# A change to a kernel

A Trainium2 kernel in Tile for eight cores. Each change is traced through the code before it is run; then its result is given, and at the end why.

## The inputs

From the reference program:

~~~python
kernel_name = 'mk_audio_tower_d1_tok_audfeat1024_r4_6f4d16'
~~~

The reference program's inputs, by name, type and shape, before any split over the cores:

~~~text
x: bfloat16 [8, 750, 256]
L0_tok_conv_w: bfloat16 [256, 256, 2]
L0_tok_conv_b: bfloat16 [256]
L0_tok_ln_gamma: bfloat16 [256]
L0_tok_ln_beta: bfloat16 [256]
L0_attn_Wq: bfloat16 [1024, 256]
L0_attn_Wk: bfloat16 [256, 256]
L0_attn_Wv: bfloat16 [256, 256]
L0_attn_Wo: bfloat16 [256, 1024]
L0_ffn_wg1: bfloat16 [256, 64]
L0_ffn_bg1: bfloat16 [64]
L0_ffn_wg2: bfloat16 [64, 8]
L0_ffn_w_in: bfloat16 [8, 256, 512]
L0_ffn_w_out: bfloat16 [8, 512, 256]
~~~

## The kernel

This version passes the check below.

~~~python
import concourse.bass as bass
from concourse import mybir
F32 = mybir.dt.float32
BF16 = mybir.dt.bfloat16
F16 = mybir.dt.float16
ACT = mybir.ActivationFunctionType
ALU = mybir.AluOpType
AX = mybir.AxisListType
NT = 3
L = 750
S = 375
D = 256
NE = 8
EPS = 1e-5
LAST = S - 2 * 128
def input_shard_spec():
    return {"x": (("core_a", "core_b", "hbm"), None, None)}
def kernel(tc, ins, outs):
    nc = tc.nc
    pe, dve, act, pool, sp = nc.tensor, nc.vector, nc.scalar, nc.gpsimd, nc.sync
    out = outs[0]
    with (
        tc.tile_pool(name="const", bufs=1) as const,
        tc.tile_pool(name="wk", bufs=2) as wk,
        tc.tile_pool(name="att", bufs=3) as att,
        tc.tile_pool(name="psS", bufs=2, space=bass.MemoryType.PSUM) as psS,
        tc.tile_pool(name="psT", bufs=2, space=bass.MemoryType.PSUM) as psT,
        tc.tile_pool(name="psM", bufs=2, space=bass.MemoryType.PSUM) as psM,
    ):
        def ct(shape, dt, name):
            return const.tile(shape, dt, name=name)
        x_sb = ct([128, NT, 512], BF16, "x_sb")
        dve.memset(x_sb[:, 2, :], 0.0)
        xv = ins["x"].rearrange("a (t k) c -> (a t) (k c)", k=2)
        sp.dma_start(out=x_sb[:, 0, :], in_=xv[0:128])
        cw_sb = ct([128, 2, 512], BF16, "cw_sb")
        act.dma_start(out=cw_sb[:], in_=ins["L0_tok_conv_w"].rearrange("(h p) i k -> p h (i k)", p=128))
        sp.dma_start(out=x_sb[:, 1, :], in_=xv[128:256])
        sp.dma_start(out=x_sb[0:LAST, 2, :], in_=xv[256:S])
        gam = ct([128, D], BF16, "gam")
        bet = ct([128, D], BF16, "bet")
        cb = ct([128, D], BF16, "cb")
        pool.dma_start(out=cb[:], in_=ins["L0_tok_conv_b"][:].partition_broadcast(128))
        pool.dma_start(out=gam[:], in_=ins["L0_tok_ln_gamma"][:].partition_broadcast(128))
        pool.dma_start(out=bet[:], in_=ins["L0_tok_ln_beta"][:].partition_broadcast(128))
        wq_sb = ct([128, 8, D], BF16, "wq_sb")
        wqv = ins["L0_attn_Wq"].rearrange("(x u j d) c -> u x d j c", x=2, u=2, j=4, d=64)
        for u in range(2):
            for xx in range(2):
                act.dma_start(out=wq_sb[u * 64:(u + 1) * 64, xx * 4:(xx + 1) * 4, :], in_=wqv[u, xx])
        wk_sb = ct([128, 2, D], BF16, "wk_sb")
        act.dma_start(out=wk_sb[:], in_=ins["L0_attn_Wk"].rearrange("(h p) c -> p h c", p=128))
        wv_sb = ct([128, 2, D], BF16, "wv_sb")
        act.dma_start(out=wv_sb[:], in_=ins["L0_attn_Wv"].rearrange("(h p) c -> p h c", p=128))
        wo_sb = ct([128, 2, 1024], BF16, "wo_sb")
        sp.dma_start(out=wo_sb[:], in_=ins["L0_attn_Wo"].rearrange("(h p) c -> p h c", p=128))
        wg1 = ct([128, 2, 64], BF16, "wg1")
        sp.dma_start(out=wg1[:], in_=ins["L0_ffn_wg1"].rearrange("(k p) g -> p k g", p=128))
        bg1b = ct([64, 1], BF16, "bg1b")
        sp.dma_start(out=bg1b[:], in_=ins["L0_ffn_bg1"].rearrange("(g o) -> g o", o=1))
        wg2b = ct([64, NE], BF16, "wg2b")
        sp.dma_start(out=wg2b[:], in_=ins["L0_ffn_wg2"][:, :])
        win = ct([128, NE, 2, 512], BF16, "win")
        wout = ct([128, NE, 4, D], BF16, "wout")
        for e in range(NE):
            sp.dma_start(out=win[:, e], in_=ins["L0_ffn_w_in"][e].rearrange("(k p) f -> p k f", p=128))
            sp.dma_start(out=wout[:, e], in_=ins["L0_ffn_w_out"][e].rearrange("(f p) d -> p f d", p=128))
        idb = ct([128, 128], BF16, "idb")
        idh = ct([128, 128], F16, "idh")
        cmask = ct([128, 128], F16, "cmask")
        emask = ct([128, 128], F16, "emask")
        for t in (idb, idh):
            dve.memset(t[:], 0.0)
            pool.affine_select(out=t[:], in_=t[:], compare_op=ALU.not_equal, fill=1.0, base=0,
                               pattern=[[-1, 128]], channel_multiplier=1)
        dve.memset(cmask[:], 0.0)
        pool.affine_select(out=cmask[:], in_=cmask[:], compare_op=ALU.is_ge, fill=-100.0, base=0,
                           pattern=[[-1, 128]], channel_multiplier=1)
        dve.memset(emask[:], 0.0)
        pool.affine_select(out=emask[:], in_=emask[:], compare_op=ALU.is_gt, fill=-100.0, base=0,
                           pattern=[[1, 128]], channel_multiplier=-1)
        nhalf = ct([128, 1], F32, "nhalf")
        dve.memset(nhalf[:], -0.5)
        econ = ct([128, NE], F32, "econ")
        dve.memset(econ[:], 2.718281828459045)
        bg1 = ct([64, 1], F32, "bg1")
        pool.tensor_copy(out=bg1[:], in_=bg1b[:])
        wg2 = ct([64, NE], F32, "wg2")
        pool.tensor_copy(out=wg2[:], in_=wg2b[:])
        def transposes(blocks, dst, copy):
            pt = psT.tile([128, 8, 128], BF16, name="pt")
            for k, b in enumerate(blocks):
                pe.transpose(pt[:, k, :], b, idb[:])
            copy(out=dst, in_=pt[:, 0:len(blocks), :])
        cwT = ct([128, 4, D], BF16, "cwT")
        cwv = cw_sb[:].rearrange("p h (i k) -> p h k i", k=2)
        transposes([cwv[:, h, j // 2, (j % 2) * 128:(j % 2 + 1) * 128] for j in range(4) for h in range(2)],
                   cwT[:].rearrange("p j (h o) -> p (j h) o", h=2), dve.tensor_copy)
        xT = ct([128, 4, NT, 128], BF16, "xT")
        xs = ct([128, NT, D], F32, "xs")
        h_sb = ct([128, NT, D], F32, "h_sb")
        xnT = ct([128, 2, NT, 128], BF16, "xnT")
        def rstd_of(mv, name):
            ve = wk.tile([128, 1], F32, name=name + "v")
            pool.tensor_scalar(out=ve[:], in0=mv[:, 1:2], scalar1=EPS, scalar2=None, op0=ALU.add)
            r = wk.tile([128, 1], F32, name=name + "r")
            pool.tensor_tensor(out=r[:], in0=ve[:], in1=nhalf[:], op=ALU.pow)
            return r
        def norm(src, dst, name):
            st = wk.tile([128, 6], F32, name=name + "st")
            dve.bn_stats(out=st[:], in_=src)
            mv = wk.tile([128, 2], F32, name=name + "mv")
            dve.bn_aggr(out=mv[:], in_=st[:])
            r = rstd_of(mv, name)
            dve.tensor_scalar(out=dst, in0=src, scalar1=mv[:, 0:1], scalar2=r[:], op0=ALU.subtract, op1=ALU.mult)
        for i in range(NT):
            transposes([x_sb[:, i, j * 128:(j + 1) * 128] for j in range(4)], xT[:, :, i, :], act.copy)
            pool.tensor_tensor(out=xs[:, i, :], in0=x_sb[:, i, 0:256], in1=x_sb[:, i, 256:512], op=ALU.add)
            dve.scalar_tensor_tensor(out=xs[:, i, :], in0=xs[:, i, :], scalar=0.5, in1=cb[:], op0=ALU.mult, op1=ALU.add)
            ps = psM.tile([128, 512], F32, name="m")
            for j in range(4):
                pe.matmul(ps[:, 0:D], lhsT=xT[:, j, i, :], rhs=cwT[:, j, :], start=(j == 0), stop=(j == 3))
            y = wk.tile([128, D], F32, name="y")
            dve.tensor_tensor(out=y[:], in0=ps[:, 0:D], in1=xs[:, i, :], op=ALU.add)
            yn = wk.tile([128, D], F32, name="yn")
            norm(y[:], yn[:], "n0")
            dve.tensor_tensor(out=yn[:], in0=yn[:], in1=gam[:], op=ALU.mult)
            dve.tensor_tensor(out=h_sb[:, i, :], in0=yn[:], in1=bet[:], op=ALU.add)
            xn = wk.tile([128, D], BF16, name="xn")
            norm(h_sb[:, i, :], xn[:], "n1")
            transposes([xn[:, 0:128], xn[:, 128:256]], xnT[:, :, i, :], act.copy)
        wqT = ct([128, 2, 8, 128], BF16, "wqT")
        for kc in range(2):
            transposes([wq_sb[:, m, kc * 128:(kc + 1) * 128] for m in range(8)], wqT[:, kc], dve.tensor_copy)
        wkvT = ct([128, 2, 512], BF16, "wkvT")
        transposes([w[:, hh, kc * 128:(kc + 1) * 128] for kc in range(2) for w in (wk_sb, wv_sb) for hh in range(2)],
                   wkvT[:].rearrange("p k (m c) -> p (k m) c", m=4), dve.tensor_copy)
        woT = ct([128, 8, D], BF16, "woT")
        for ch in range(2):
            transposes([wo_sb[:, ch, m * 128:(m + 1) * 128] for m in range(8)],
                       woT[:, :, ch * 128:(ch + 1) * 128], dve.tensor_copy)
        QT = ct([128, 8, NT, 128], BF16, "QT")
        KT = ct([128, 2, NT, 128], BF16, "KT")
        V = ct([128, NT, 4, 65], BF16, "V")
        dve.memset(V[:], 1.0)
        xa = xnT[:].rearrange("p k t n -> p k (t n)")
        for xx in range(2):
            ps = psM.tile([128, 512], F32, name="m")
            for kc in range(2):
                pe.matmul(ps[:, 0:384], lhsT=wkvT[:, kc, xx * 128:(xx + 1) * 128], rhs=xa[:, kc, :], start=(kc == 0), stop=(kc == 1))
            dve.tensor_copy(out=KT[:, xx].rearrange("p t n -> p (t n)"), in_=ps[:, 0:384])
        for i in range(NT):
            ps = psM.tile([128, 512], F32, name="m")
            for kc in range(2):
                pe.matmul(ps[:, 0:D], lhsT=xnT[:, kc, i, :], rhs=wkvT[:, kc, 256:512], start=(kc == 0), stop=(kc == 1))
            dve.tensor_copy(out=V[:, i, :, 0:64], in_=ps[:, 0:D].rearrange("p (g d) -> p g d", g=4))
        for m in range(8):
            ps = psM.tile([128, 512], F32, name="m")
            for kc in range(2):
                pe.matmul(ps[:, 0:384], lhsT=wqT[:, kc, m, :], rhs=xa[:, kc, :], start=(kc == 0), stop=(kc == 1))
            (act.copy if m % 2 else dve.tensor_copy)(out=QT[:, m].rearrange("p t n -> p (t n)"), in_=ps[:, 0:384])
        SC = 1.0 / 8.0 / 30.0
        O_sb = [ct([128, 16, 64], BF16, "O%d" % i) for i in range(NT)]
        def attention(i):
            K = (i + 1) * 128
            nj = 4 >> i
            if i == 2:
                nj = 1
            nh = 2 * nj
            KA = KT[:].rearrange("p x t n -> p x (t n)")
            for xx in range(2):
                for j0 in range(0, 4, nj):
                    s = psS.tile([128, 2, 512], F32, name="s")
                    for jj in range(nj):
                        for u in range(2):
                            pe.matmul(s[:, u, jj * K:(jj + 1) * K],
                                      lhsT=QT[u * 64:(u + 1) * 64, xx * 4 + j0 + jj, i, :],
                                      rhs=KA[u * 64:(u + 1) * 64, xx, 0:K], start=True, stop=True)
                    t = att.tile([128, nh, K], F16, name="t%d" % i)
                    tu = t[:].rearrange("p (u j) k -> p u (j k)", u=2)
                    act.activation(out=tu, in_=s[:, :, 0:nj * K], func=ACT.Tanh, scale=SC)
                    pool.tensor_tensor(out=t[:, :, K - 128:K], in0=t[:, :, K - 128:K],
                                       in1=cmask[:].unsqueeze(1).to_broadcast([128, nh, 128]), op=ALU.add)
                    if i == 2:
                        pool.tensor_tensor(out=t[:, :, 0:128], in0=t[:, :, 0:128],
                                           in1=emask[:].unsqueeze(1).to_broadcast([128, nh, 128]), op=ALU.add)
                    f1 = att.tile([128, nh, K // 2], F16, name="f1%d" % i)
                    dve.tensor_tensor(out=f1[:], in0=t[:, :, 0:K // 2], in1=t[:, :, K // 2:K], op=ALU.max)
                    f2 = att.tile([128, nh, K // 4], F16, name="f2%d" % i)
                    dve.tensor_tensor(out=f2[:], in0=f1[:, :, 0:K // 4], in1=f1[:, :, K // 4:K // 2], op=ALU.max)
                    mx = att.tile([128, nh], F32, name="mx%d" % i)
                    dve.tensor_reduce(out=mx[:], in_=f2[:], axis=AX.X, op=ALU.max)
                    nm = att.tile([128, nh], F32, name="nm%d" % i)
                    dve.tensor_scalar(out=nm[:], in0=mx[:], scalar1=-30.0, scalar2=None, op0=ALU.mult)
                    p = att.tile([128, nh, K], F16, name="p%d" % i)
                    for hh in range(nh):
                        act.activation(out=p[:, hh, :], in_=t[:, hh, :], func=ACT.Exp, scale=30.0, bias=nm[:, hh:hh + 1])
                    nb = i + 1
                    pt = psT.tile([128, 8, 128], F16, name="pt")
                    for hh in range(nh):
                        for b in range(nb):
                            pe.transpose(pt[:, hh * nb + b, :], p[:, hh, b * 128:(b + 1) * 128], idh[:])
                    pT = att.tile([128, 8, 128], F16, name="pT")
                    dve.tensor_copy(out=pT[:, 0:nh * nb, :], in_=pt[:, 0:nh * nb, :])
                    for u in range(2):
                        o = psM.tile([128, 512], F32, name="m")
                        ov = o[:, 0:nj * 65].rearrange("p (j d) -> p j d", j=nj)
                        for jj in range(nj):
                            hh = u * nj + jj
                            for b in range(nb):
                                pe.matmul(ov[:, jj, :], lhsT=pT[:, hh * nb + b, :], rhs=V[:, b, 2 * xx + u, :],
                                          start=(b == 0), stop=(b == nb - 1))
                        rc = att.tile([128, nj, 1], F32, name="rc%d" % i)
                        dve.reciprocal(out=rc[:], in_=ov[:, :, 64:65])
                        h0 = 4 * (2 * xx + u) + j0
                        dve.tensor_tensor(out=O_sb[i][:, h0:h0 + nj, :], in0=ov[:, :, 0:64],
                                          in1=rc[:].to_broadcast([128, nj, 64]), op=ALU.mult)
        h2 = ct([128, NT, D], F32, "h2")
        x2T = ct([128, NT, 2, 128], BF16, "x2T")
        gates = ct([128, NT, NE], F32, "gates")
        def project(i):
            of = O_sb[i][:].rearrange("p h d -> p (h d)")
            oT = wk.tile([128, 8, 128], BF16, name="oT")
            transposes([of[:, m * 128:(m + 1) * 128] for m in range(8)], oT[:], dve.tensor_copy)
            ps = psM.tile([128, 512], F32, name="m")
            for m in range(8):
                pe.matmul(ps[:, 0:D], lhsT=oT[:, m, :], rhs=woT[:, m, :], start=(m == 0), stop=(m == 7))
            dve.tensor_tensor(out=h2[:, i, :], in0=ps[:, 0:D], in1=h_sb[:, i, :], op=ALU.add)
            xn2 = wk.tile([128, D], BF16, name="xn2")
            norm(h2[:, i, :], xn2[:], "n2")
            transposes([xn2[:, 0:128], xn2[:, 128:256]], x2T[:, i], dve.tensor_copy)
        def route(i):
            ps = psM.tile([128, 512], F32, name="m")
            for kc in range(2):
                pe.matmul(ps[0:64, 0:128], lhsT=wg1[:, kc, :], rhs=x2T[:, i, kc, :], start=(kc == 0), stop=(kc == 1))
            gT = wk.tile([64, 128], F32, name="gT")
            act.activation(out=gT[:], in_=ps[0:64, 0:128], func=ACT.Gelu, bias=bg1[:], scale=1.0)
            lp = psM.tile([128, 512], F32, name="m")
            pe.matmul(lp[:, 0:NE], lhsT=gT[:], rhs=wg2[:], start=True, stop=True)
            lg = wk.tile([128, NE], F32, name="lg")
            dve.tensor_copy(out=lg[:], in_=lp[:, 0:NE])
            mx = wk.tile([128, 8], F32, name="mx8")
            dve.max(out=mx[:], in_=lg[:])
            dl = wk.tile([128, NE], F32, name="dl")
            dve.tensor_scalar(out=dl[:], in0=lg[:], scalar1=mx[:, 0:1], scalar2=None, op0=ALU.subtract)
            ex = wk.tile([128, NE], F32, name="ex")
            pool.tensor_tensor(out=ex[:], in0=econ[:], in1=dl[:], op=ALU.pow)
            sm = wk.tile([128, 1], F32, name="sm")
            dve.tensor_reduce(out=sm[:], in_=ex[:], axis=AX.X, op=ALU.add)
            rs = wk.tile([128, 1], F32, name="rs")
            dve.reciprocal(out=rs[:], in_=sm[:])
            sel = wk.tile([128, NE], F32, name="sel")
            dve.tensor_scalar(out=sel[:], in0=lg[:], scalar1=mx[:, 1:2], scalar2=rs[:], op0=ALU.is_ge, op1=ALU.mult)
            dve.tensor_tensor(out=gates[:, i, :], in0=ex[:], in1=sel[:], op=ALU.mult)
        ob = [ct([128, D], BF16, "ob%d" % i) for i in range(NT)]
        def moe(i):
            acc = h2[:, i, :]
            for e0 in range(0, NE, 2):
                hp = psS.tile([128, 2, 512], F32, name="s")
                for ee in range(2):
                    for f in range(4):
                        for kc in range(2):
                            pe.matmul(hp[:, ee, f * 128:(f + 1) * 128], lhsT=win[:, e0 + ee, kc, f * 128:(f + 1) * 128],
                                      rhs=x2T[:, i, kc, :], start=(kc == 0), stop=(kc == 1))
                hT = att.tile([128, 2, 4, 128], BF16, name="hT")
                act.activation(out=hT[:].rearrange("p e f n -> p e (f n)"), in_=hp[:], func=ACT.Gelu)
                op = psM.tile([128, 512], F32, name="m")
                for ee in range(2):
                    for f in range(4):
                        pe.matmul(op[:, ee * D:(ee + 1) * D], lhsT=hT[:, ee, f, :], rhs=wout[:, e0 + ee, f, :],
                                  start=(f == 0), stop=(f == 3))
                for ee in range(2):
                    e = e0 + ee
                    if e == NE - 1:
                        dst = ob[i][:]
                    else:
                        nacc = wk.tile([128, D], F32, name="acc")
                        dst = nacc[:]
                    dve.scalar_tensor_tensor(out=dst, in0=op[:, ee * D:(ee + 1) * D], scalar=gates[:, i, e:e + 1],
                                             in1=acc, op0=ALU.mult, op1=ALU.add)
                    acc = dst
        ev = [ct([128, 8, D], BF16, "ev%d" % i) for i in range(NT)]
        for i in range(NT):
            attention(i)
            project(i)
        with tc.collective(replica_groups=[list(range(8))], shared_outs=[e[:] for e in ev], sems=NT) as cc:
            for i in range(NT):
                route(i)
                moe(i)
                inc = cc.remote_dma_broadcast_einops(ev[i][:], ob[i][:], remote_sem=cc.sems[i], repeat="R p f -> S p R f")
                cc.wait_inc(cc.sems[i], inc, acquire=[ev[i][:]])
                n = 128 if i < 2 else LAST
                sp.dma_start(out=out[:, i * 128:i * 128 + n, :].rearrange("r p f -> p r f"), in_=ev[i][0:n])
~~~

## The check

Each version is built for the chip and then run in the instruction-level simulator with its race detector on. The run must end, and the outputs must be finite and agree with the reference within bounds. A version can fail by a data race, a semaphore race, a deadlock, NaN or inf, wrong values, a read of memory that it has not written, or a refusal by the build. The simulator fills memory that was never written with NaN and refuses most reads of bytes that still belong to an earlier tile. Tile gives a tile its slot at its first write; tiles of one tag take their slots in the order in which the code first writes them, while other ready work may be reordered; a deadlock over slots is found when the kernel is built.

## Change 1, to the kernel above

~~~diff
--- before.py
+++ after.py
@@ -21,203 +21,224 @@
     out = outs[0]
     with (
         tc.tile_pool(name="const", bufs=1) as const,
-        tc.tile_pool(name="wk", bufs=2) as wk,
-        tc.tile_pool(name="att", bufs=3) as att,
+        tc.tile_pool(name="wk", bufs=3) as wk,
+        tc.tile_pool(name="att", bufs=4) as att,
         tc.tile_pool(name="psS", bufs=2, space=bass.MemoryType.PSUM) as psS,
         tc.tile_pool(name="psT", bufs=2, space=bass.MemoryType.PSUM) as psT,
         tc.tile_pool(name="psM", bufs=2, space=bass.MemoryType.PSUM) as psM,
     ):
         def ct(shape, dt, name):
             return const.tile(shape, dt, name=name)
+        idb = ct([128, 128], BF16, "idb")
+        idl = ct([128, 128], BF16, "idl")
+        idh = ct([128, 128], F16, "idh")
+        for t, v in ((idb, 1.0), (idl, 0.5), (idh, 1.0)):
+            dve.memset(t[:], 0.0)
+            pool.affine_select(out=t[:], in_=t[:], compare_op=ALU.not_equal, fill=v, base=0,
+                               pattern=[[-1, 128]], channel_multiplier=1)
         x_sb = ct([128, NT, 512], BF16, "x_sb")
+        cw_sb = ct([128, 2, 512], BF16, "cw_sb")
+        cb0 = ct([128, D], BF16, "cb0")
+        on0 = ct([128, 128], BF16, "on0")
         dve.memset(x_sb[:, 2, :], 0.0)
-        xv = ins["x"].rearrange("a (t k) c -> (a t) (k c)", k=2)
-        sp.dma_start(out=x_sb[:, 0, :], in_=xv[0:128])
-        cw_sb = ct([128, 2, 512], BF16, "cw_sb")
-        act.dma_start(out=cw_sb[:], in_=ins["L0_tok_conv_w"].rearrange("(h p) i k -> p h (i k)", p=128))
-        sp.dma_start(out=x_sb[:, 1, :], in_=xv[128:256])
-        sp.dma_start(out=x_sb[0:LAST, 2, :], in_=xv[256:S])
-        gam = ct([128, D], BF16, "gam")
-        bet = ct([128, D], BF16, "bet")
-        cb = ct([128, D], BF16, "cb")
-        pool.dma_start(out=cb[:], in_=ins["L0_tok_conv_b"][:].partition_broadcast(128))
-        pool.dma_start(out=gam[:], in_=ins["L0_tok_ln_gamma"][:].partition_broadcast(128))
-        pool.dma_start(out=bet[:], in_=ins["L0_tok_ln_beta"][:].partition_broadcast(128))
-        wq_sb = ct([128, 8, D], BF16, "wq_sb")
-        wqv = ins["L0_attn_Wq"].rearrange("(x u j d) c -> u x d j c", x=2, u=2, j=4, d=64)
-        for u in range(2):
-            for xx in range(2):
-                act.dma_start(out=wq_sb[u * 64:(u + 1) * 64, xx * 4:(xx + 1) * 4, :], in_=wqv[u, xx])
-        wk_sb = ct([128, 2, D], BF16, "wk_sb")
-        act.dma_start(out=wk_sb[:], in_=ins["L0_attn_Wk"].rearrange("(h p) c -> p h c", p=128))
-        wv_sb = ct([128, 2, D], BF16, "wv_sb")
-        act.dma_start(out=wv_sb[:], in_=ins["L0_attn_Wv"].rearrange("(h p) c -> p h c", p=128))
-        wo_sb = ct([128, 2, 1024], BF16, "wo_sb")
-        sp.dma_start(out=wo_sb[:], in_=ins["L0_attn_Wo"].rearrange("(h p) c -> p h c", p=128))
-        wg1 = ct([128, 2, 64], BF16, "wg1")
-        sp.dma_start(out=wg1[:], in_=ins["L0_ffn_wg1"].rearrange("(k p) g -> p k g", p=128))
-        bg1b = ct([64, 1], BF16, "bg1b")
-        sp.dma_start(out=bg1b[:], in_=ins["L0_ffn_bg1"].rearrange("(g o) -> g o", o=1))
-        wg2b = ct([64, NE], BF16, "wg2b")
-        sp.dma_start(out=wg2b[:], in_=ins["L0_ffn_wg2"][:, :])
-        win = ct([128, NE, 2, 512], BF16, "win")
-        wout = ct([128, NE, 4, D], BF16, "wout")
-        for e in range(NE):
-            sp.dma_start(out=win[:, e], in_=ins["L0_ffn_w_in"][e].rearrange("(k p) f -> p k f", p=128))
-            sp.dma_start(out=wout[:, e], in_=ins["L0_ffn_w_out"][e].rearrange("(f p) d -> p f d", p=128))
-        idb = ct([128, 128], BF16, "idb")
-        idh = ct([128, 128], F16, "idh")
-        cmask = ct([128, 128], F16, "cmask")
-        emask = ct([128, 128], F16, "emask")
-        for t in (idb, idh):
-            dve.memset(t[:], 0.0)
-            pool.affine_select(out=t[:], in_=t[:], compare_op=ALU.not_equal, fill=1.0, base=0,
-                               pattern=[[-1, 128]], channel_multiplier=1)
-        dve.memset(cmask[:], 0.0)
-        pool.affine_select(out=cmask[:], in_=cmask[:], compare_op=ALU.is_ge, fill=-100.0, base=0,
-                           pattern=[[-1, 128]], channel_multiplier=1)
-        dve.memset(emask[:], 0.0)
-        pool.affine_select(out=emask[:], in_=emask[:], compare_op=ALU.is_gt, fill=-100.0, base=0,
-                           pattern=[[1, 128]], channel_multiplier=-1)
+        dve.memset(cb0[:], 0.0)
+        dve.memset(on0[:], 1.0)
         nhalf = ct([128, 1], F32, "nhalf")
         dve.memset(nhalf[:], -0.5)
         econ = ct([128, NE], F32, "econ")
         dve.memset(econ[:], 2.718281828459045)
+        xv = ins["x"].rearrange("a (t k) c -> (a t) (k c)", k=2)
+        gam = ct([128, D], BF16, "gam")
+        bet = ct([128, D], BF16, "bet")
+        wq_sb = ct([128, 8, D], BF16, "wq_sb")
+        wk_sb = ct([128, 2, D], BF16, "wk_sb")
+        wv_sb = ct([128, 2, D], BF16, "wv_sb")
+        wo_sb = ct([128, 2, 1024], BF16, "wo_sb")
+        wg1 = ct([128, 2, 64], BF16, "wg1")
+        bg1b = ct([64, 1], BF16, "bg1b")
+        wg2b = ct([64, NE], BF16, "wg2b")
+        win = ct([128, NE, 2, 512], BF16, "win")
+        wout = ct([128, NE, 4, D], BF16, "wout")
+        sp.dma_start(out=x_sb[:, 0, :], in_=xv[0:128])
+        act.dma_start(out=cw_sb[:], in_=ins["L0_tok_conv_w"].rearrange("(h p) i k -> p h (i k)", p=128))
+        sp.dma_start(out=x_sb[:, 1, :], in_=xv[128:256])
+        sp.dma_start(out=x_sb[0:LAST, 2, :], in_=xv[256:S])
+        act.dma_start(out=cb0[0:1, :], in_=ins["L0_tok_conv_b"].rearrange("(a c) -> a c", a=1))
+        sp.dma_start(out=wq_sb[:], in_=ins["L0_attn_Wq"].rearrange("(m p) c -> p m c", p=128))
+        sp.dma_start(out=gam[:], in_=ins["L0_tok_ln_gamma"][:].partition_broadcast(128))
+        sp.dma_start(out=bet[:], in_=ins["L0_tok_ln_beta"][:].partition_broadcast(128))
+        sp.dma_start(out=wk_sb[:], in_=ins["L0_attn_Wk"].rearrange("(h p) c -> p h c", p=128))
+        sp.dma_start(out=wv_sb[:], in_=ins["L0_attn_Wv"].rearrange("(h p) c -> p h c", p=128))
+        sp.dma_start(out=wo_sb[:], in_=ins["L0_attn_Wo"].rearrange("(h p) c -> p h c", p=128))
+        sp.dma_start(out=wg1[:], in_=ins["L0_ffn_wg1"].rearrange("(k p) g -> p k g", p=128))
+        sp.dma_start(out=bg1b[:], in_=ins["L0_ffn_bg1"].rearrange("(g o) -> g o", o=1))
+        sp.dma_start(out=wg2b[:], in_=ins["L0_ffn_wg2"][:, :])
+        for e in range(0, NE, 2):
+            for ee in range(2):
+                sp.dma_start(out=win[:, e + ee], in_=ins["L0_ffn_w_in"][e + ee].rearrange("(k p) f -> p k f", p=128))
+            for ee in range(2):
+                sp.dma_start(out=wout[:, e + ee], in_=ins["L0_ffn_w_out"][e + ee].rearrange("(f p) d -> p f d", p=128))
         bg1 = ct([64, 1], F32, "bg1")
-        pool.tensor_copy(out=bg1[:], in_=bg1b[:])
         wg2 = ct([64, NE], F32, "wg2")
-        pool.tensor_copy(out=wg2[:], in_=wg2b[:])
-        def transposes(blocks, dst, copy):
+        def transposes(blocks, dst, copy, dt=BF16, ident=None):
             pt = psT.tile([128, 8, 128], BF16, name="pt")
             for k, b in enumerate(blocks):
                 pe.transpose(pt[:, k, :], b, idb[:])
             copy(out=dst, in_=pt[:, 0:len(blocks), :])
         cwT = ct([128, 4, D], BF16, "cwT")
         cwv = cw_sb[:].rearrange("p h (i k) -> p h k i", k=2)
+        xT = ct([128, NT, 4, 128], BF16, "xT")
+        h_sb = ct([128, NT, D], F32, "h_sb")
+        xnT = ct([128, NT, 2, 128], BF16, "xnT")
+        def xpose_x(i, copy):
+            transposes([x_sb[:, i, j * 128:(j + 1) * 128] for j in range(4)], xT[:, i], copy)
+        xpose_x(0, dve.tensor_copy)
         transposes([cwv[:, h, j // 2, (j % 2) * 128:(j % 2 + 1) * 128] for j in range(4) for h in range(2)],
                    cwT[:].rearrange("p j (h o) -> p (j h) o", h=2), dve.tensor_copy)
-        xT = ct([128, 4, NT, 128], BF16, "xT")
-        xs = ct([128, NT, D], F32, "xs")
-        h_sb = ct([128, NT, D], F32, "h_sb")
-        xnT = ct([128, 2, NT, 128], BF16, "xnT")
-        def rstd_of(mv, name):
+        xpose_x(1, act.copy)
+        xpose_x(2, act.copy)
+        def stats(src, name):
+            st = wk.tile([128, 6], F32, name=name + "st")
+            dve.bn_stats(out=st[:], in_=src)
+            mv = wk.tile([128, 2], F32, name=name + "mv")
+            dve.bn_aggr(out=mv[:], in_=st[:])
             ve = wk.tile([128, 1], F32, name=name + "v")
             pool.tensor_scalar(out=ve[:], in0=mv[:, 1:2], scalar1=EPS, scalar2=None, op0=ALU.add)
             r = wk.tile([128, 1], F32, name=name + "r")
             pool.tensor_tensor(out=r[:], in0=ve[:], in1=nhalf[:], op=ALU.pow)
-            return r
-        def norm(src, dst, name):
-            st = wk.tile([128, 6], F32, name=name + "st")
-            dve.bn_stats(out=st[:], in_=src)
-            mv = wk.tile([128, 2], F32, name=name + "mv")
-            dve.bn_aggr(out=mv[:], in_=st[:])
-            r = rstd_of(mv, name)
-            dve.tensor_scalar(out=dst, in0=src, scalar1=mv[:, 0:1], scalar2=r[:], op0=ALU.subtract, op1=ALU.mult)
-        for i in range(NT):
-            transposes([x_sb[:, i, j * 128:(j + 1) * 128] for j in range(4)], xT[:, :, i, :], act.copy)
-            pool.tensor_tensor(out=xs[:, i, :], in0=x_sb[:, i, 0:256], in1=x_sb[:, i, 256:512], op=ALU.add)
-            dve.scalar_tensor_tensor(out=xs[:, i, :], in0=xs[:, i, :], scalar=0.5, in1=cb[:], op0=ALU.mult, op1=ALU.add)
+            return mv, r
+        def conv(i):
             ps = psM.tile([128, 512], F32, name="m")
             for j in range(4):
-                pe.matmul(ps[:, 0:D], lhsT=xT[:, j, i, :], rhs=cwT[:, j, :], start=(j == 0), stop=(j == 3))
-            y = wk.tile([128, D], F32, name="y")
-            dve.tensor_tensor(out=y[:], in0=ps[:, 0:D], in1=xs[:, i, :], op=ALU.add)
-            yn = wk.tile([128, D], F32, name="yn")
-            norm(y[:], yn[:], "n0")
-            dve.tensor_tensor(out=yn[:], in0=yn[:], in1=gam[:], op=ALU.mult)
-            dve.tensor_tensor(out=h_sb[:, i, :], in0=yn[:], in1=bet[:], op=ALU.add)
-            xn = wk.tile([128, D], BF16, name="xn")
-            norm(h_sb[:, i, :], xn[:], "n1")
-            transposes([xn[:, 0:128], xn[:, 128:256]], xnT[:, :, i, :], act.copy)
-        wqT = ct([128, 2, 8, 128], BF16, "wqT")
-        for kc in range(2):
-            transposes([wq_sb[:, m, kc * 128:(kc + 1) * 128] for m in range(8)], wqT[:, kc], dve.tensor_copy)
-        wkvT = ct([128, 2, 512], BF16, "wkvT")
-        transposes([w[:, hh, kc * 128:(kc + 1) * 128] for kc in range(2) for w in (wk_sb, wv_sb) for hh in range(2)],
-                   wkvT[:].rearrange("p k (m c) -> p (k m) c", m=4), dve.tensor_copy)
-        woT = ct([128, 8, D], BF16, "woT")
-        for ch in range(2):
-            transposes([wo_sb[:, ch, m * 128:(m + 1) * 128] for m in range(8)],
-                       woT[:, :, ch * 128:(ch + 1) * 128], dve.tensor_copy)
-        QT = ct([128, 8, NT, 128], BF16, "QT")
+                pe.matmul(ps[:, 0:D], lhsT=xT[:, i, j, :], rhs=cwT[:, j, :], start=(j == 0), stop=False)
+            pe.matmul(ps[:, 0:D], lhsT=on0[:], rhs=cb0[:], start=False, stop=False)
+            for j in range(4):
+                pe.matmul(ps[:, (j % 2) * 128:(j % 2 + 1) * 128], lhsT=xT[:, i, j, :], rhs=idl[:], start=False, stop=(j == 3))
+            return ps
+        def ln_front(i, ps):
+            mv, r = stats(ps[:, 0:D], "n0")
+            a = wk.tile([128, D], F32, name="a")
+            dve.scalar_tensor_tensor(out=a[:], in0=ps[:, 0:D], scalar=mv[:, 0:1], in1=gam[:], op0=ALU.subtract, op1=ALU.mult)
+            dve.scalar_tensor_tensor(out=h_sb[:, i, :], in0=a[:], scalar=r[:], in1=bet[:], op0=ALU.mult, op1=ALU.add)
+        def ln_apply(src, name, dst):
+            mv, r = stats(src, name)
+            dve.tensor_scalar(out=dst, in0=src, scalar1=mv[:, 0:1], scalar2=r[:], op0=ALU.subtract, op1=ALU.mult)
+        QT = ct([128, NT, 8, 128], BF16, "QT")
         KT = ct([128, 2, NT, 128], BF16, "KT")
         V = ct([128, NT, 4, 65], BF16, "V")
-        dve.memset(V[:], 1.0)
-        xa = xnT[:].rearrange("p k t n -> p k (t n)")
-        for xx in range(2):
+        pool.memset(V[:, :, :, 64:65], 1.0)
+        pool.tensor_copy(out=bg1[:], in_=bg1b[:])
+        pool.tensor_copy(out=wg2[:], in_=wg2b[:])
+        wqT = ct([128, 2, 1024], BF16, "wqT")
+        wkvT = ct([128, 2, 512], BF16, "wkvT")
+        woT = ct([128, 8, D], BF16, "woT")
+        def front_b(i):
+            xn = wk.tile([128, D], BF16, name="xn")
+            ln_apply(h_sb[:, i, :], "n1", xn[:])
+            transposes([xn[:, 0:128], xn[:, 128:256]], xnT[:, i], dve.tensor_copy)
+        def qkv(i):
             ps = psM.tile([128, 512], F32, name="m")
+            for xx in range(2):
+                for kc in range(2):
+                    pe.matmul(ps[:, xx * 128:(xx + 1) * 128], lhsT=wkvT[:, kc, xx * 128:(xx + 1) * 128], rhs=xnT[:, i, kc, :],
+                              start=(kc == 0), stop=(kc == 1))
             for kc in range(2):
-                pe.matmul(ps[:, 0:384], lhsT=wkvT[:, kc, xx * 128:(xx + 1) * 128], rhs=xa[:, kc, :], start=(kc == 0), stop=(kc == 1))
-            dve.tensor_copy(out=KT[:, xx].rearrange("p t n -> p (t n)"), in_=ps[:, 0:384])
-        for i in range(NT):
-            ps = psM.tile([128, 512], F32, name="m")
-            for kc in range(2):
-                pe.matmul(ps[:, 0:D], lhsT=xnT[:, kc, i, :], rhs=wkvT[:, kc, 256:512], start=(kc == 0), stop=(kc == 1))
-            dve.tensor_copy(out=V[:, i, :, 0:64], in_=ps[:, 0:D].rearrange("p (g d) -> p g d", g=4))
-        for m in range(8):
-            ps = psM.tile([128, 512], F32, name="m")
-            for kc in range(2):
-                pe.matmul(ps[:, 0:384], lhsT=wqT[:, kc, m, :], rhs=xa[:, kc, :], start=(kc == 0), stop=(kc == 1))
-            (act.copy if m % 2 else dve.tensor_copy)(out=QT[:, m].rearrange("p t n -> p (t n)"), in_=ps[:, 0:384])
+                pe.matmul(ps[:, 256:512], lhsT=xnT[:, i, kc, :], rhs=wkvT[:, kc, 256:512], start=(kc == 0), stop=(kc == 1))
+            dve.tensor_copy(out=KT[:, :, i, :], in_=ps[:, 0:256].rearrange("p (x n) -> p x n", x=2))
+            dve.tensor_copy(out=V[:, i, :, 0:64], in_=ps[:, 256:512].rearrange("p (g d) -> p g d", g=4))
+            qs = psS.tile([128, 2, 512], F32, name="s")
+            for m in range(8):
+                xx, j = divmod(m, 4)
+                for kc in range(2):
+                    pe.matmul(qs[:, xx, j * 128:(j + 1) * 128], lhsT=wqT[:, kc, m * 128:(m + 1) * 128], rhs=xnT[:, i, kc, :], start=(kc == 0), stop=(kc == 1))
+            qv = qs[:].rearrange("p x (j n) -> p x j n", j=4)
+            act.copy(out=QT[:, i, 0:4, :], in_=qv[:, 0])
+            (act.copy if i == 0 else dve.tensor_copy)(out=QT[:, i, 4:8, :], in_=qv[:, 1])
+        pss = [conv(0), conv(1)]
+        ln_front(0, pss[0])
+        pss.append(conv(2))
+        for kc in range(2):
+            pt = psT.tile([128, 8, 128], BF16, name="pt")
+            for m in range(8):
+                pe.transpose(pt[:, m, :], wq_sb[:, m, kc * 128:(kc + 1) * 128], idb[:])
+            for xx in range(2):
+                act.copy(out=wqT[:, kc, xx * 512:(xx + 1) * 512].rearrange("c (j u d) -> c u j d", u=2, j=4),
+                         in_=pt[:, xx * 4:(xx + 1) * 4, :].rearrange("c m o -> c (m o)").rearrange("c (u j d) -> c u j d", u=2, j=4))
+        transposes([w[:, hh, kc * 128:(kc + 1) * 128] for kc in range(2) for w in (wk_sb, wv_sb) for hh in range(2)],
+                   wkvT[:].rearrange("p k (m c) -> p (k m) c", m=4), act.copy)
+        front_b(0)
+        ln_front(1, pss[1])
+        ln_front(2, pss[2])
+        qkv(0)
+        front_b(1)
+        front_b(2)
         SC = 1.0 / 8.0 / 30.0
         O_sb = [ct([128, 16, 64], BF16, "O%d" % i) for i in range(NT)]
-        def attention(i):
+        KA = KT[:].rearrange("p x t n -> p x (t n)")
+        NJ = (4, 2, 1)
+        def stage_a(u):
+            i, xx, j0 = u
             K = (i + 1) * 128
-            nj = 4 >> i
+            nj = NJ[i]
+            nh = 2 * nj
+            s = psS.tile([128, 2, 512], F32, name="s")
+            for jj in range(nj):
+                for v in range(2):
+                    pe.matmul(s[:, v, jj * K:(jj + 1) * K], lhsT=QT[v * 64:(v + 1) * 64, i, xx * 4 + j0 + jj, :],
+                              rhs=KA[v * 64:(v + 1) * 64, xx, 0:K], start=True, stop=True)
+            t = att.tile([128, nh, K], F16, name="t%d" % i)
+            act.activation(out=t[:].rearrange("p (u j) k -> p u (j k)", u=2), in_=s[:, :, 0:nj * K], func=ACT.Tanh, scale=SC)
+            pool.affine_select(out=t[:, :, K - 128:K], in_=t[:, :, K - 128:K], compare_op=ALU.is_ge, fill=-100.0, base=0,
+                               pattern=[[0, nh], [-1, 128]], channel_multiplier=1)
             if i == 2:
-                nj = 1
+                pool.affine_select(out=t[:, :, 0:128], in_=t[:, :, 0:128], compare_op=ALU.is_gt, fill=-100.0, base=0,
+                                   pattern=[[0, nh], [1, 128]], channel_multiplier=-1)
+            f1 = att.tile([128, nh, K // 2], F16, name="f1%d" % i)
+            dve.tensor_tensor(out=f1[:], in0=t[:, :, 0:K // 2], in1=t[:, :, K // 2:K], op=ALU.max)
+            f2 = att.tile([128, nh, K // 4], F16, name="f2%d" % i)
+            dve.tensor_tensor(out=f2[:], in0=f1[:, :, 0:K // 4], in1=f1[:, :, K // 4:K // 2], op=ALU.max)
+            mx = att.tile([128, nh], F32, name="mx%d" % i)
+            dve.tensor_reduce(out=mx[:], in_=f2[:], axis=AX.X, op=ALU.max)
+            nm = att.tile([128, nh], F32, name="nm%d" % i)
+            dve.tensor_scalar(out=nm[:], in0=mx[:], scalar1=-30.0, scalar2=None, op0=ALU.mult)
+            return t, nm
+        def stage_b(u, t, nm):
+            i, xx, j0 = u
+            K = (i + 1) * 128
+            nj = NJ[i]
             nh = 2 * nj
-            KA = KT[:].rearrange("p x t n -> p x (t n)")
-            for xx in range(2):
-                for j0 in range(0, 4, nj):
-                    s = psS.tile([128, 2, 512], F32, name="s")
-                    for jj in range(nj):
-                        for u in range(2):
-                            pe.matmul(s[:, u, jj * K:(jj + 1) * K],
-                                      lhsT=QT[u * 64:(u + 1) * 64, xx * 4 + j0 + jj, i, :],
-                                      rhs=KA[u * 64:(u + 1) * 64, xx, 0:K], start=True, stop=True)
-                    t = att.tile([128, nh, K], F16, name="t%d" % i)
-                    tu = t[:].rearrange("p (u j) k -> p u (j k)", u=2)
-                    act.activation(out=tu, in_=s[:, :, 0:nj * K], func=ACT.Tanh, scale=SC)
-                    pool.tensor_tensor(out=t[:, :, K - 128:K], in0=t[:, :, K - 128:K],
-                                       in1=cmask[:].unsqueeze(1).to_broadcast([128, nh, 128]), op=ALU.add)
-                    if i == 2:
-                        pool.tensor_tensor(out=t[:, :, 0:128], in0=t[:, :, 0:128],
-                                           in1=emask[:].unsqueeze(1).to_broadcast([128, nh, 128]), op=ALU.add)
-                    f1 = att.tile([128, nh, K // 2], F16, name="f1%d" % i)
-                    dve.tensor_tensor(out=f1[:], in0=t[:, :, 0:K // 2], in1=t[:, :, K // 2:K], op=ALU.max)
-                    f2 = att.tile([128, nh, K // 4], F16, name="f2%d" % i)
-                    dve.tensor_tensor(out=f2[:], in0=f1[:, :, 0:K // 4], in1=f1[:, :, K // 4:K // 2], op=ALU.max)
-                    mx = att.tile([128, nh], F32, name="mx%d" % i)
-                    dve.tensor_reduce(out=mx[:], in_=f2[:], axis=AX.X, op=ALU.max)
-                    nm = att.tile([128, nh], F32, name="nm%d" % i)
-                    dve.tensor_scalar(out=nm[:], in0=mx[:], scalar1=-30.0, scalar2=None, op0=ALU.mult)
-                    p = att.tile([128, nh, K], F16, name="p%d" % i)
-                    for hh in range(nh):
-                        act.activation(out=p[:, hh, :], in_=t[:, hh, :], func=ACT.Exp, scale=30.0, bias=nm[:, hh:hh + 1])
-                    nb = i + 1
-                    pt = psT.tile([128, 8, 128], F16, name="pt")
-                    for hh in range(nh):
-                        for b in range(nb):
-                            pe.transpose(pt[:, hh * nb + b, :], p[:, hh, b * 128:(b + 1) * 128], idh[:])
-                    pT = att.tile([128, 8, 128], F16, name="pT")
-                    dve.tensor_copy(out=pT[:, 0:nh * nb, :], in_=pt[:, 0:nh * nb, :])
-                    for u in range(2):
-                        o = psM.tile([128, 512], F32, name="m")
-                        ov = o[:, 0:nj * 65].rearrange("p (j d) -> p j d", j=nj)
-                        for jj in range(nj):
-                            hh = u * nj + jj
-                            for b in range(nb):
-                                pe.matmul(ov[:, jj, :], lhsT=pT[:, hh * nb + b, :], rhs=V[:, b, 2 * xx + u, :],
-                                          start=(b == 0), stop=(b == nb - 1))
-                        rc = att.tile([128, nj, 1], F32, name="rc%d" % i)
-                        dve.reciprocal(out=rc[:], in_=ov[:, :, 64:65])
-                        h0 = 4 * (2 * xx + u) + j0
-                        dve.tensor_tensor(out=O_sb[i][:, h0:h0 + nj, :], in0=ov[:, :, 0:64],
-                                          in1=rc[:].to_broadcast([128, nj, 64]), op=ALU.mult)
+            nb = i + 1
+            p = att.tile([128, nh, K], F16, name="p%d" % i)
+            for hh in range(nh):
+                act.activation(out=p[:, hh, :], in_=t[:, hh, :], func=ACT.Exp, scale=30.0, bias=nm[:, hh:hh + 1])
+            pt = psT.tile([128, 8, 128], F16, name="pt")
+            for hh in range(nh):
+                for b in range(nb):
+                    pe.transpose(pt[:, hh * nb + b, :], p[:, hh, b * 128:(b + 1) * 128], idh[:])
+            pT = att.tile([128, 8, 128], F16, name="pT")
+            dve.tensor_copy(out=pT[:, 0:nh * nb, :], in_=pt[:, 0:nh * nb, :])
+            og = O_sb[i][:].rearrange("p (x u j) d -> p x u j d", x=2, u=2)
+            for v0, nv in (((0, 1), (1, 1)) if i == 0 else ((0, 2),)):
+                o = psM.tile([128, 512], F32, name="m")
+                n = nv * nj
+                ov = o[:, 0:n * 65].rearrange("p (h d) -> p h d", h=n)
+                for q in range(n):
+                    hh = v0 * nj + q
+                    for b in range(nb):
+                        pe.matmul(ov[:, q, :], lhsT=pT[:, hh * nb + b, :], rhs=V[:, b, 2 * xx + hh // nj, :],
+                                  start=(b == 0), stop=(b == nb - 1))
+                rc = att.tile([128, n, 1], F32, name="rc%d" % i)
+                dve.reciprocal(out=rc[:], in_=ov[:, :, 64:65])
+                dve.tensor_tensor(out=og[:, xx, v0:v0 + nv, j0:j0 + nj, :],
+                                  in0=ov[:, :, 0:64].rearrange("p (u j) d -> p u j d", u=nv),
+                                  in1=rc[:].rearrange("p (u j) o -> p u j o", u=nv).to_broadcast([128, nv, nj, 64]), op=ALU.mult)
         h2 = ct([128, NT, D], F32, "h2")
         x2T = ct([128, NT, 2, 128], BF16, "x2T")
         gates = ct([128, NT, NE], F32, "gates")
+        def wo_prep():
+            for ch in range(2):
+                transposes([wo_sb[:, ch, m * 128:(m + 1) * 128] for m in range(8)],
+                           woT[:, :, ch * 128:(ch + 1) * 128], dve.tensor_copy)
         def project(i):
             of = O_sb[i][:].rearrange("p h d -> p (h d)")
             oT = wk.tile([128, 8, 128], BF16, name="oT")
@@ -227,7 +248,7 @@
                 pe.matmul(ps[:, 0:D], lhsT=oT[:, m, :], rhs=woT[:, m, :], start=(m == 0), stop=(m == 7))
             dve.tensor_tensor(out=h2[:, i, :], in0=ps[:, 0:D], in1=h_sb[:, i, :], op=ALU.add)
             xn2 = wk.tile([128, D], BF16, name="xn2")
-            norm(h2[:, i, :], xn2[:], "n2")
+            ln_apply(h2[:, i, :], "n2", xn2[:])
             transposes([xn2[:, 0:128], xn2[:, 128:256]], x2T[:, i], dve.tensor_copy)
         def route(i):
             ps = psM.tile([128, 512], F32, name="m")
@@ -280,14 +301,42 @@
                                              in1=acc, op0=ALU.mult, op1=ALU.add)
                     acc = dst
         ev = [ct([128, 8, D], BF16, "ev%d" % i) for i in range(NT)]
-        for i in range(NT):
-            attention(i)
-            project(i)
-        with tc.collective(replica_groups=[list(range(8))], shared_outs=[e[:] for e in ev], sems=NT) as cc:
-            for i in range(NT):
-                route(i)
-                moe(i)
-                inc = cc.remote_dma_broadcast_einops(ev[i][:], ob[i][:], remote_sem=cc.sems[i], repeat="R p f -> S p R f")
-                cc.wait_inc(cc.sems[i], inc, acquire=[ev[i][:]])
-                n = 128 if i < 2 else LAST
-                sp.dma_start(out=out[:, i * 128:i * 128 + n, :].rearrange("r p f -> p r f"), in_=ev[i][0:n])
+        def send(cc, i):
+            inc = cc.remote_dma_broadcast_einops(ev[i][:], ob[i][:], remote_sem=cc.sems[i], repeat="R p f -> S p R f")
+            cc.wait_inc(cc.sems[i], inc, acquire=[ev[i][:]])
+            n = 128 if i < 2 else LAST
+            sp.dma_start(out=out[:, i * 128:i * 128 + n, :].rearrange("r p f -> p r f"), in_=ev[i][0:n])
+        units = {i: [(i, xx, j0) for xx in range(2) for j0 in range(0, 4, NJ[i])] for i in range(NT)}
+        pend = []
+        def push(us, depth=1):
+            for u in us:
+                pend.append((u, stage_a(u)))
+                while len(pend) > depth:
+                    v, st = pend.pop(0)
+                    stage_b(v, *st)
+        with (
+            tc.manual_schedule(engines={mybir.EngineType.Activation}),
+            tc.collective(replica_groups=[list(range(8))], shared_outs=[e[:] for e in ev], sems=NT) as cc,
+        ):
+            push(units[0])
+            qkv(1)
+            qkv(2)
+            push(units[2][:2])
+            wo_prep()
+            project(0)
+            push(units[2][2:6])
+            route(0)
+            moe(0)
+            push(units[2][6:])
+            push(units[1][:2])
+            send(cc, 0)
+            project(2)
+            push(units[1][2:])
+            push([], 0)
+            route(2)
+            moe(2)
+            send(cc, 2)
+            project(1)
+            route(1)
+            moe(1)
+            send(cc, 1)
~~~

### Trace

1. The hunks in order.
 - Pools: `wk` goes from 2 to 3 buffers and `att` from 3 to 4. The PSUM pools are unchanged.
 - Constants: `idl` (0.5 on the diagonal), `cb0` and `on0` are new; `cmask`, `emask`, `xs` and `cb` go.
 - Loads: reordered. `wq_sb` is loaded plainly as `(m p)`, and `cb0[0:1, :]` takes the bias.
 - `conv`, `ln_front`, `ln_apply`: the bias and the mean of token pairs move into the PSUM accumulation, tag `m`.
 - `qkv(i)`: per tile, tags `m` and `s`. `QT`, `xT` and `xnT` change index order.
 - Attention: split into `stage_a` (tags `s`, `t`, `f1`, `f2`, `mx`, `nm`) and `stage_b` (`p`, `pt`, `pT`, `m`, `rc`), with masks by `affine_select`.
 - Tail: `push` with list `pend`, the order of tiles 0, 2, 1, `manual_schedule` for Activation, and `send`.

2. Space. With small tiles taken at 32 bytes per partition, `att` holds `t` 5632, `f1` 2816, `f2` 1408, `p` 5632, `pT` 2048, `hT` 2048 and small tiles 288. That is 19872, times 4 = 79488. `wk` holds about 6240, times 3 = 18720. `const` adds to about 105024 (`win` and `wout` 32768, `ev` 12288, the rest as printed). The total is about 203232 bytes, against about 208 KiB = 212992, so it fits. PSUM: `s` 2x2 banks, `pt` 2, `m` 2, which makes 8 of 8.

3. Does `conv` give the same sum? The first matmul, j=0, has `start` over columns 0:256, and all later ones accumulate. `on0` against `cb0` sums 128 rows of which only row 0 is nonzero: `dve.memset(cb0[:], 0.0)` writes the others and the DMA writes row 0 afterwards. That adds the bias once. `rhs=idl[:]` with `xT[:, i, j, :]` adds half of x to column half `j % 2`; j=0,1 give token one and j=2,3 token two. This equals the old `xs`. Columns 0:128 end at j=2 with `stop=False`; the Trainium skill's PSUM page says `last_mm` has no observable effect. The sum is right.

4. Do two `m` buffers hold three convs? `conv(0)` and `conv(1)` take both. `ln_front(0, pss[0])` ends the reads of the first before `conv(2)` in code order. `ln_front(1)` and `ln_front(2)` precede `qkv(0)`, which wants the next one. No cycle here.

5. Does the new layer norm match? `a = (y - mean) * gam`, then `a * r + bet`, is the old product in another order. DVE reads one PSUM tensor per instruction, which is legal.

6. Is the Wq order kept? Old columns for m = xx*4+j were (u d). Now `c (j u d) -> c u j d` on the output meets `c (u j d) -> c u j d` on the input, so slot (j, u, d) gets row (u, j, d) of half xx. `QT[:, i, 0:4]` takes `qv[:, 0]` and 4:8 takes `qv[:, 1]`, matching `xx * 4 + j0 + jj`.

7. Do the groups in one bank spoil each other in `qkv`? Each pair kc=0,1 finishes before the next `start`, which clears bits and not data. K, K and V use columns 0:128, 128:256 and 256:512. The values survive.

8. Masks: keep where p - k >= 0, else -100; for i=2, keep where k - p > 0 in the first block. The old code added -100 at the same places. After `scale=30.0`, both forms make exp vanish. The memory is SBUF, legal for Pool.

9. `stage_b` indices. For i=0 there are two passes of n=4 heads, 260 columns. For i=1, n=4, nb=2, 8 blocks of `pt`. For i=2, n=2, nb=3, 6 blocks. `hh // nj` gives u, and `og[:, xx, v0:v0 + nv, j0:j0 + nj, :]` is head 4(2xx+u)+j0, as before. `V` columns 0:64 come from `qkv`, column 64 from `pool.memset`.

10. Does every `stage_a` get its `stage_b`? The function reads: `for u in us:`, then `pend.append((u, stage_a(u)))`, then, inside the same loop, `while len(pend) > depth:`. Run by hand with depth 1:
 - `push(units[0])`: (0,0,0) waits, (0,1,0) is appended, (0,0,0) is popped. One is left.
 - `push(units[2][:2])`: appending (2,0,0) pops (0,1,0); appending (2,0,1) pops (2,0,0). O_sb[0] is complete before `project(0)`.
 - `push(units[2][2:6])` and `push(units[2][6:])` leave the last, (2,1,3), pending.
 - `push(units[1][:2])`: appending (1,0,0) pops (2,1,3); appending (1,0,2) pops (1,0,0). O_sb[2] is complete before `project(2)`.
 - `push(units[1][2:])`: appending (1,1,0) pops (1,0,2); appending (1,1,2) pops (1,1,0). Left: (1,1,2).

11. Does `push([], 0)` drain that last one? With `us = []` the `for` body runs zero times, and the `while` sits in that body. So depth 0 is never tested, and nothing is popped. No later `push` exists. `stage_b((1, 1, 2), ...)` is therefore never emitted.

12. What is missing? For i=1, xx=1, j0=2, nj=2, `og[:, 1, 0:2, 2:4, :]` covers heads 8+2, 8+3, 12+2 and 12+3, that is 10, 11, 14 and 15 of `O_sb[1]`. The other twelve are written by the three units that did run. Is there another writer? `O_sb` is made by `ct` with no memset, and only `stage_b` writes it. None.

13. Who reads them? `project(1)` takes `of[:, m * 128:(m + 1) * 128]` for m=0..7. Block m=5 holds heads 10 and 11, and m=7 holds 14 and 15. `pe.transpose(pt[:, k, :], b, idb[:])` reads both blocks whole. These bytes were never written on any core; the tile's other parts were, so the tile has its slot. `O1` is in `const` with one buffer under its own name, so no earlier tile is involved.

14. Remaining places. The Activation order follows the code: each Exp follows its own Tanh, and each Gelu of `route` or `moe` follows the `project` of its tile, whose attention stages come earlier. No wait on a later Activation instruction shows. The unused `t` and `nm` of (1,1,2) have four `att` slots and no later claimant that would block. Each `send` uses its own semaphore `cc.sems[i]` and its own `ev[i]`.

15. Weighing. The arithmetic and slots of the rewrite close. The undrained unit is certain on every schedule: `project(1)` transposes four never-written heads. In the simulator those bytes are NaN, which would go on through `woT` into h2 and the output of tile 1. The first event is the read of unwritten memory, with NaN as its consequence, so the forecast is a failure by an unwritten read, with NaN the near alternative label.

Verdict before the run: it reads memory that it has not written, or goes out of bounds (chance of passing: 3 in 100).

### Result

The version produced NaN or inf.

~~~text
concourse.bass_interp.WorkerFailure: Worker process crashed during simulation: 3 (exit code 1), 7 (exit code 1)
Worker 3 raised bass_rust.NonfiniteError: pt_1455 has 32768 nan elements, 25%
(The other workers' errors are in this exception's `raised`, and on stderr.)
~~~

## Trying a fix

Steps 11 to 13 found this. On worker 3 (7 also crashed), `pt_1455` has 32768 NaN elements: two 128x128 blocks, 25% of its eight, matching m=5 and m=7 of `project(1)`. A repair must run the pending `stage_b` where `push([], 0)` does nothing.

~~~diff
--- before.py
+++ after.py
@@ -333,5 +333,7 @@
             project(2)
             push(units[1][2:])
-            push([], 0)
+            while pend:
+                v, st = pend.pop(0)
+                stage_b(v, *st)
             route(2)
             moe(2)
~~~

The loop pops (1,1,2), so heads 10, 11, 14 and 15 of `O_sb[1]` are written before `project(1)`. No tile tag is new and SBUF and PSUM totals stay. Its four Exp instructions follow their Tanh in Activation order, before `route(2)`. What remains is a fault that the NaN hid in the last projection, the sends or the final comparison; the traced arithmetic makes one unlikely. Chance of passing: 90 in 100.

The patched version passed the check.

The run confirms that emitting the pending `stage_b` removes the NaN, that slots hold in the build, and that Activation order and values hold in the simulator; the patched version was not run on a chip. The patch cures the fault and gives up no part of the change. `push` keeps its nested `while`, so an empty list still drains nothing there, but no printed call now passes one.

## Why change 1 failed

The rule comes from the code: a depth test inside `for u in us:` is reached once per new unit, so a flush that brings no new unit must test the list outside that loop. Before the change no list existed: `attention(i)` ran each unit from its scores to its `O_sb` write in one loop body, so every head was written before `project(i)`.

The program is wrong in itself: on a chip four heads of tile 1 would never be computed and leftover SBUF bytes would enter the output (not run).

The trace in hindsight. The forecast before the change was run was right about the cause; the kind it named, an unwritten read, was reported as NaN, its near alternative. Step 11 decided it: "the `for` body runs zero times". Steps 10, 12 and 13 hold on recount, and so do step 2's sums. Step 15's "the first event is the read of unwritten memory" did not give the label: the run reported the nonfinite `pt`. Its "go on through `woT` into h2" was not reached, since the run stopped at `pt`. The patched version keeps the order of sends and clears slots in the build, and Activation order and `send` in the simulator.

To carry over. When a loop is software-pipelined through a pending list, run the final flush call by hand with its actual arguments: a drain test nested in the loop over new items does nothing for an empty list, and the last item's outputs stay unwritten.
